# A change to a kernel

A Trainium2 kernel in Tile for eight cores. Each change is traced through the code before it is run; then its result is given, and at the end why.

## The inputs

From the reference program:

~~~python
kernel_name = 'mk_cond_resid_d2_seqx_r2_710a6b'
~~~

The reference program's inputs, by name, type and shape, before any split over the cores:

~~~text
x: bfloat16 [8, 512, 512]
cond_1024: bfloat16 [8, 512]
mask_Bx1x1xS_ff0: bfloat16 [8, 1, 1, 512]
L0_cond_c_attn_w: bfloat16 [512, 1536]
L0_cond_c_attn_b: bfloat16 [1536]
L0_cond_c_proj_w: bfloat16 [512, 512]
L0_cond_c_proj_b: bfloat16 [512]
L0_cond_uk_w: bfloat16 [512, 512]
L0_cond_uk_b: bfloat16 [512]
L0_cond_uv_w: bfloat16 [512, 512]
L0_cond_uv_b: bfloat16 [512]
L1_cond_Wx: bfloat16 [512, 512]
L1_cond_Wh: bfloat16 [512, 512]
L1_cond_b: bfloat16 [512]
~~~

## The kernel

This version passes the check below.

~~~python
import concourse.bass as bass
from concourse import mybir
from concourse.libnrt import PhysicalAddress, logical_to_physical_core_id
from concourse.masks import make_identity
from concourse.kernels.custom_comms.operand import get_peer_info
BF = mybir.dt.bfloat16
F32 = mybir.dt.float32
ACT = mybir.ActivationFunctionType
ALU = mybir.AluOpType
ENG = mybir.EngineType
RANKS = ("core_a", "core_b", "hbm")
T, D, H, HD = 512, 512, 16, 32
L = 8
C = T // L
E = 48
W = 4
V = 2
U = L // V
GROUPS = [(u, 0, E) for u in range(U)] + [(u, E, C) for u in range(U)]
def input_shard_spec():
    return {
        "x": (RANKS, None, None),
        "cond_1024": (RANKS, None),
        "mask_Bx1x1xS_ff0": (RANKS, None, None, None),
    }
def to_rank0(arm):
    first = arm.logical - arm.logical % 8
    pa = PhysicalAddress.from_phys(
        logical_to_physical_core_id(first, arm.node_id_4), node_id=arm.node_id_4
    )
    return get_peer_info(arm.pa, pa)
def from_ranks(arm):
    total = 0
    for r in range(1, 8):
        pa = PhysicalAddress.from_phys(
            logical_to_physical_core_id(arm.logical + r, arm.node_id_4), node_id=arm.node_id_4
        )
        total += bin(get_peer_info(pa, arm.pa).peer_dma_mask).count("1")
    return total
TOL2 = 2.0 ** -14
LO, HI = 1e-18, 1e18
MASK_MAX = 5000.0
class Plan:
    LAT = {"PE": 210, "ACT": 190, "DVE": 130, "POOL": 130}
    def __init__(self, rings):
        self.rings, self.tasks = rings, []
    def add(self, eng, deps, emit, take=None, free=None, at=0, bias=0):
        t = dict(eng=eng, deps=[d for d in deps if d is not None], emit=emit, take=take, free=free, at=at, bias=bias,
                 i=len(self.tasks), users=[])
        for d in t["deps"]:
            d["users"].append(t)
        self.tasks.append(t)
        return t
    def order(self):
        for t in reversed(self.tasks):
            t["tail"] = min(t["eng"].values()) + t["bias"] + max([u["tail"] + 190 for u in t["users"]], default=0)
        free = {}
        taken = {r: [] for r in self.rings}
        left, out = list(self.tasks), []
        while left:
            best = None
            for t in left:
                if any("end" not in d for d in t["deps"]):
                    continue
                ready0 = t["at"]
                if t["take"]:
                    old = taken[t["take"]]
                    n = len(old) - self.rings[t["take"]]
                    if n >= 0:
                        if "freed" not in old[n]:
                            continue
                        ready0 = max(ready0, old[n]["freed"] + 180)
                for e, dur in t["eng"].items():
                    ready = max([ready0] + [d["end"] + (self.LAT[d["on"]] if d["on"] != e else 60 if e == "DVE" else 0)
                                            for d in t["deps"]])
                    start = max(ready, free.get(e, 0))
                    key = (start + (0 if len(t["eng"]) == 1 else dur // 8), -t["tail"], t["i"])
                    if best is None or key < best[0]:
                        best = (key, t, e, start, dur)
            _, t, e, start, dur = best
            t["on"], t["start"], t["end"] = e, start, start + dur
            free[e] = t["end"]
            if t["take"]:
                taken[t["take"]].append(t)
            if t["free"] is not None:
                t["free"]["freed"] = t["end"]
            left.remove(t)
            out.append(t)
        return out
def kernel(tc, ins, outs):
    nc = tc.nc
    x, out = ins["x"], outs[0]
    scale = float(HD) ** -0.5
    with tc.sbuf_pool(name="const", bufs=1) as cp:
        with (
            tc.sbuf_pool(name="early", bufs=1) as ep,
            tc.sbuf_pool(name="work", bufs=2) as wp,
        ):
            vec = ep.tile([32, 128], BF, name="vec")
            x_sb = ep.tile([128, 4, D], BF, name="x_sb")
            wq, wk, wv, uk, uv = (ep.tile([128, 4, 512], BF, name=n) for n in ("wq", "wk", "wv", "uk", "uv"))
            wo, wx, wh = (cp.tile([128, 4, 512], BF, name=n) for n in ("wo", "wx", "wh"))
            bv = ep.tile([128, 512], BF, name="bv")
            img = ep.tile([128, 512], BF, name="img")
            ca = ins["L0_cond_c_attn_w"].rearrange("(k p) e -> p k e", p=128)
            cab = ins["L0_cond_c_attn_b"]
            rows = lambda ap, n: ap.rearrange("(r p) -> r p", r=n)
            tiled = lambda n: ins[n].rearrange("(k p) e -> p k e", p=128)
            nc.sync.dma_start(out=x_sb[:, 0, :], in_=x[0, 0:128, :])
            nc.scalar.dma_start(out=vec[0:8, :], in_=rows(cab[0:1024], 8))
            nc.sync.dma_start(out=wq[:], in_=ca[:, :, 0:512])
            nc.scalar.dma_start(out=vec[24:28, :], in_=rows(ins["mask_Bx1x1xS_ff0"][0, 0, 0, :], 4))
            nc.sync.dma_start(out=wk[:], in_=ca[:, :, 512:1024])
            nc.scalar.dma_start(out=vec[12:16, :], in_=rows(ins["L0_cond_uk_b"], 4))
            nc.scalar.dma_start(out=vec[16:20, :], in_=rows(ins["L0_cond_uv_b"], 4))
            nc.scalar.dma_start(out=vec[28:32, :], in_=rows(ins["cond_1024"][0, :], 4))
            nc.sync.dma_start(out=x_sb[:, 1, :], in_=x[0, 128:256, :])
            nc.scalar.dma_start(out=img[:], in_=ins["cond_1024"][0, :].partition_broadcast(128))
            nc.gpsimd.dma_start(out=vec[8:12, :], in_=rows(ins["L0_cond_c_proj_b"], 4))
            nc.gpsimd.dma_start(out=vec[20:24, :], in_=rows(ins["L1_cond_b"], 4))
            nc.sync.dma_start(out=uk[:], in_=tiled("L0_cond_uk_w"))
            nc.sync.dma_start(out=uv[:], in_=tiled("L0_cond_uv_w"))
            nc.sync.dma_start(out=wv[:], in_=ca[:, :, 1024:1536])
            nc.scalar.dma_start(out=bv[:], in_=cab[1024:1536].partition_broadcast(128))
            nc.sync.dma_start(out=x_sb[:, 2:4, :], in_=x[0, 256:512, :].rearrange("(b p) d -> p b d", p=128))
            nc.sync.dma_start(out=wo[:], in_=tiled("L0_cond_c_proj_w"))
            nc.sync.dma_start(out=wx[:], in_=tiled("L1_cond_Wx"))
            nc.sync.dma_start(out=wh[:], in_=tiled("L1_cond_Wh"))
            zero = ep.tile([128, 512], BF, name="zero")
            nc.vector.memset(zero[:], 0.0)
            ident = cp.tile([128, 128], BF, name="ident")
            make_identity(nc, ident[:])
            v_aug = cp.tile([128, 4, H, HD + 1], BF, name="v_aug")
            nc.gpsimd.memset(v_aug[:, :, :, HD : HD + 1], 1.0)
            bm = cp.tile([128, 4, H], BF, name="bm")
            nc.gpsimd.memset(bm[:], 1.0)
            nc.gpsimd.affine_select(out=bm[:], in_=bm[:], pattern=[[128, 4], [-32, H]],
                                    compare_op=ALU.is_ge, fill=0.0, base=0, channel_multiplier=1)
            nc.gpsimd.affine_select(out=bm[:], in_=bm[:], pattern=[[-128, 4], [32, H]],
                                    compare_op=ALU.is_ge, fill=0.0, base=31, channel_multiplier=-1)
            vi = cp.tile([H, 2, 2, 4, HD + 1], BF, name="vi")
            nc.gpsimd.memset(vi[:], 0.0)
            hot = cp.tile([H, 4, 2, 2], BF, name="hot")
            nc.gpsimd.memset(hot[:], 0.0)
            nc.gpsimd.affine_select(out=hot[:], in_=hot[:], pattern=[[-4, 4], [-2, 2], [-1, 2]],
                                    compare_op=ALU.not_equal, fill=1.0, base=0, channel_multiplier=1)
            for a in range(2):
                nc.gpsimd.tensor_copy(out=vi[:, a, :, :, HD], in_=hot[:, :, a].rearrange("p g r -> p r g"))
            st = [cp.tile([128, 4, C + 1], BF, name=f"st{i}") for i in range(W)]
            nc.gpsimd.memset(st[0][:], 0.0)
            nc.gpsimd.memset(st[1][:], 0.0)
            ones = cp.tile([128, 128], BF, name="ones")
            nc.vector.memset(ones[:], 1.0)
            mtol = cp.tile([128, 128], BF, name="mtol")
            nc.vector.memset(mtol[:], -TOL2)
            chk = cp.tile([128, 68], BF, name="chk")
            ok = cp.tile([128, 68], F32, name="ok")
            good = cp.tile([128, 68 + C - 2], F32, name="good")
            flags = cp.tile([128, 8, 1], F32, name="flags")
            flag = cp.tile([128, 1], F32, name="flag")
            bad = cp.tile([128, 1], mybir.dt.int32, name="bad")
            cols = cp.tile([128, 32], F32, name="cols")
            xT = cp.tile([128, 4, T], BF, name="xT")
            qT = cp.tile([128, 4, T], BF, name="qT")
            kT = cp.tile([128, 4, T], BF, name="kT")
            ki = cp.tile([128, 4, H], BF, name="ki")
            bmv = cp.tile([128, 4, H], BF, name="bmv")
            imgc = cp.tile([128, 8], F32, name="imgc")
            x1T = cp.tile([128, 4, U, C, V], BF, name="x1T")
            xwT = cp.tile([128, 4, U, C, V], BF, name="xwT")
            hst = cp.tile([128, 4, U, C, V], BF, name="hst")
            rz = cp.tile([128, 4, 2, 2, 4], F32, name="rz")
            Y = [cp.tile([V * (c1 - c0), 8, D], BF, name=f"Y{i}") for i, (_, c0, c1) in enumerate(GROUPS)]
            BQ, BK, BP, BUK, BUV, B1, MK, IM = (slice(4 * i, 4 * i + 4) for i in range(8))
            uvc = lambda ap: ap.rearrange("p (c u v) -> p u c v", u=U, v=V)
            def evac(eng, dst, src, b=None, n=128):
                if eng == "DVE":
                    if b is None:
                        nc.vector.tensor_copy(out=dst, in_=src)
                    else:
                        bias = cols[:, b].unsqueeze(2)
                        if len(dst.shape) == 4:
                            bias = bias.unsqueeze(3)
                        nc.vector.tensor_tensor(out=dst, in0=src, in1=bias.to_broadcast(list(dst.shape)), op=ALU.add)
                elif b is None:
                    nc.scalar.activation(out=dst, in_=src, func=ACT.Copy)
                else:
                    for m in range(4):
                        nc.scalar.activation(out=dst[:, m], in_=src[:, m], func=ACT.Identity,
                                             bias=cols[:, b.start + m : b.start + m + 1])
            ps_s = tc.psum_pool(name="ps_s", bufs=2)
            ps_a = tc.psum_pool(name="ps_a", bufs=2)
            ps_m = tc.psum_pool(name="ps_m", bufs=2)
            ALL = {ENG.PE, ENG.Activation, ENG.DVE, ENG.Pool}
            with tc.manual_schedule(engines=ALL), ps_m as pm:
                with ps_s as psS, ps_a as psA:
                    plan = Plan({"mm": 2, "s": 2, "acc": 2, "pr": 6})
                    add = plan.add
                    tl = {}
                    def mm_tile(key, shape, dt=F32):
                        tl[key] = pm.tile(shape, dt, name="mm", tag="mm")
                        return tl[key]
                    def warm():
                        p = pm.tile([128, 512], F32, name="mm", tag="mm")
                        for _ in range(8):
                            nc.tensor.matmul(p[:], lhsT=zero[:, 0:128], rhs=zero[:], start=True, stop=True)
                    def t_vectors():
                        def a(e):
                            p = mm_tile("vec", [128, 32], BF)
                            nc.tensor.transpose(p[:], vec[:], ident[0:32, 0:32])
                        def b(e):
                            nc.vector.tensor_copy(out=cols[:], in_=tl["vec"][:])
                            for i in range(W):
                                nc.vector.tensor_copy(out=st[i][:, :, 0], in_=cols[:, IM])
                        ta = add({"PE": 70}, [], a, take="mm", at=4000)
                        return add({"DVE": 340}, [ta], b, free=ta)
                    X_AT = [2600, 6600, 12500, 12500]
                    def t_xt(tb):
                        t = slice(tb * 128, tb * 128 + 128)
                        def a(e):
                            p = mm_tile(("xt", tb), [128, 4, 128], BF)
                            for k in range(4):
                                nc.tensor.transpose(p[:, k, :], x_sb[:, tb, k * 128 : k * 128 + 128], ident[:])
                        ta = add({"PE": 260}, [], a, take="mm", at=X_AT[tb])
                        return add({"DVE": 331, "ACT": 478}, [ta], lambda e: evac(e, xT[:, :, t], tl["xt", tb][:]), free=ta)
                    def t_qk(tb, w, dst, b, at, dep):
                        t = slice(tb * 128, tb * 128 + 128)
                        def a(e):
                            p = mm_tile((b.start, tb), [128, 4, 128])
                            for m in range(4):
                                for k in range(4):
                                    nc.tensor.matmul(p[:, m, :], lhsT=w[:, k, m * 128 : m * 128 + 128], rhs=xT[:, k, t],
                                                     start=(m == 0 and k == 0), stop=(k == 3), skip_group_check=True)
                        ta = add({"PE": 1060}, [dep], a, take="mm", at=at)
                        return add({"DVE": 602, "ACT": 640}, [ta, vecs], lambda e: evac(e, dst[:, :, t], tl[b.start, tb][:], b), free=ta)
                    def t_v(tb, dep):
                        t = slice(tb * 128, tb * 128 + 128)
                        def a(e):
                            p = mm_tile(("v", tb), [128, H, HD])
                            for k in range(4):
                                nc.tensor.matmul(p[:], lhsT=xT[:, k, t], rhs=wv[:, k, :], start=(k == 0), stop=(k == 3))
                        def b(e):
                            nc.vector.tensor_tensor(out=v_aug[:, tb, :, 0:HD], in0=tl["v", tb][:],
                                                    in1=bv[:].rearrange("p (h d) -> p h d", d=HD), op=ALU.add)
                        ta = add({"PE": 1060}, [dep], a, take="mm", at=11400)
                        return add({"DVE": 602}, [ta], b, free=ta)
                    def t_image():
                        last = []
                        for i, (w, b, at) in enumerate(((uk, BUK, 8200), (uv, BUV, 9800))):
                            ts = []
                            for j in range(4):
                                def a(e, w=w, i=i, j=j):
                                    junk = wp.tile([128, 512], BF, name="junk")
                                    nc.vector.tensor_tensor_reduce(
                                        out=junk[:], in0=w[:, j, :], in1=img[:], scale=1.0, scalar=0.0,
                                        op0=ALU.mult, op1=ALU.add, accum_out=imgc[:, 4 * i + j : 4 * i + j + 1])
                                ts.append(add({"DVE": 620}, [vecs], a, at=at))
                            def c(e, i=i, b=b):
                                nc.vector.tensor_tensor(out=imgc[:, 4 * i : 4 * i + 4], in0=imgc[:, 4 * i : 4 * i + 4],
                                                        in1=cols[:, b], op=ALU.add)
                                nc.vector.tensor_tensor(out=(ki, bmv)[i][:], in0=bm[:],
                                                        in1=imgc[:, 4 * i : 4 * i + 4].unsqueeze(2).to_broadcast([128, 4, H]), op=ALU.mult)
                            last.append(add({"DVE": 220}, ts, c))
                        def m(e):
                            p = mm_tile("vi", [H, 4, 2, 2, HD])
                            for g in range(4):
                                nc.tensor.matmul(p[:, g], lhsT=bmv[:, g, :], rhs=ident[:], start=(g == 0), stop=True,
                                                 skip_group_check=True)
                        def f(e):
                            for a in range(2):
                                nc.vector.tensor_copy(out=vi[:, a, :, :, 0:HD], in_=tl["vi"][:, :, a].rearrange("p g r d -> p r g d"))
                        tm = add({"PE": 260}, [last[1]], m, take="mm")
                        return last[0], add({"DVE": 662}, [tm], f, free=tm)
                    def t_image_scores(tb, q, pv):
                        t = slice(tb * 128, tb * 128 + 128)
                        def a(e):
                            p = tl["acc", tb, 0][0:H, 384:512]
                            for g in range(4):
                                nc.tensor.matmul(p, lhsT=ki[:, g, :], rhs=qT[:, g, t], start=False, stop=(g == 3),
                                                 skip_group_check=True)
                        def b(e):
                            tl["pimg", tb] = wp.tile([H, 128], BF, name="pimg", bufs=4)
                            nc.scalar.activation(out=tl["pimg", tb][:], in_=tl["acc", tb, 0][0:H, 384:512], func=ACT.Exp, scale=scale)
                        ta = add({"PE": 270}, [q, imk, pv], a)
                        return add({"ACT": 160}, [ta], b)
                    def t_unit(tb, a, j, q, k, v, first):
                        t, kk = slice(tb * 128, tb * 128 + 128), slice(j * 128, j * 128 + 128)
                        def sc(e):
                            s = tl["s", tb, a, j] = psS.tile([128, 2, 4, 128], F32, name="s")
                            for g in range(4):
                                for r in range(2):
                                    o = 32 * (2 * a + r)
                                    nc.tensor.matmul(s[:, r, g, :], lhsT=kT[o : o + 32, g, kk], rhs=qT[o : o + 32, g, t],
                                                     start=True, stop=True, skip_group_check=True)
                        def ex(e):
                            pr = tl["p", tb, a, j] = wp.tile([128, 2, 4, 128], BF, name="pr", bufs=6)
                            nc.scalar.activation(out=pr[:], in_=tl["s", tb, a, j][:], func=ACT.Exp, scale=scale,
                                                 bias=cols[:, MK.start + j : MK.start + j + 1])
                        def di(e):
                            pr = tl["p", tb, a, j]
                            nc.gpsimd.affine_select(out=pr[:], in_=pr[:], pattern=[[0, 8], [1, 128]],
                                                    compare_op=ALU.is_ge, fill=0.0, base=0, channel_multiplier=-1)
                        def pv(e):
                            if first:
                                tl["acc", tb, a] = psA.tile([128, 512], F32, name="acc")
                            o = tl["acc", tb, a][:, 0 : 8 * (HD + 1)].rearrange("p (r g d) -> p r g d", r=2, g=4)
                            for r in range(2):
                                for g in range(4):
                                    nc.tensor.matmul(o[:, r, g, :], lhsT=tl["p", tb, a, j][:, r, g, :],
                                                     rhs=v_aug[:, j, 4 * g + 2 * a + r, :],
                                                     start=(first and r == 0 and g == 0), stop=False, skip_group_check=True)
                        ts = add({"PE": 300}, [q, k], sc, take="s")
                        te = add({"ACT": 1000}, [ts], ex, take="pr", free=ts)
                        td = add({"POOL": 1040}, [te], di) if j == tb else te
                        tp = add({"PE": 300}, [td, v, prev_pv[0]], pv, take="acc" if first else None, free=te)
                        prev_pv[0] = tp
                        return tp
                    def t_finish(tb, a, acc, pvs, pimg):
                        def m(e):
                            nc.tensor.matmul(tl["acc", tb, a][:, 0 : 8 * (HD + 1)], lhsT=tl["pimg", tb][:],
                                             rhs=vi[:, a].rearrange("p r g d -> p (r g d)"),
                                             start=False, stop=True, skip_group_check=True)
                        def n(e):
                            if ("ctx", tb) not in tl:
                                tl["ctx", tb] = wp.tile([128, 4, 2, 2, HD], BF, name="ctx")
                            o = tl["acc", tb, a][:, 0 : 8 * (HD + 1)].rearrange("p (r g d) -> p r g d", r=2, g=4)
                            nc.vector.reciprocal(out=rz[:, tb, a], in_=o[:, :, :, HD])
                            nc.vector.tensor_tensor(out=tl["ctx", tb][:, :, a].rearrange("p g r d -> p r g d"), in0=o[:, :, :, 0:HD],
                                                    in1=rz[:, tb, a].unsqueeze(3).to_broadcast([128, 2, 4, HD]), op=ALU.mult)
                        tm = add({"PE": 135}, [pvs, pimg, imv], m)
                        return add({"DVE": 500}, [tm], n, free=acc)
                    def t_flip(tb, deps):
                        def m(e):
                            p = mm_tile(("ct", tb), [128, 4, 128], BF)
                            for g in range(4):
                                nc.tensor.transpose(p[:, g, :], tl["ctx", tb][:, g].rearrange("p a r d -> p (a r d)"), ident[:])
                        def n(e):
                            tl["cT", tb] = wp.tile([128, 4, 128], BF, name="ctxT")
                            evac(e, tl["cT", tb][:], tl["ct", tb][:])
                        tm = add({"PE": 260}, deps, m, take="mm")
                        return add({"DVE": 331, "ACT": 478}, [tm], n, free=tm)
                    def t_proj(tb, dep):
                        cc = slice(tb * 16, tb * 16 + 16)
                        def m(e):
                            p = mm_tile(("pp", tb), [128, 4, U, 16 * V])
                            for m in range(4):
                                o = p[:, m].rearrange("p u (c v) -> p u c v", v=V)
                                for k in range(4):
                                    nc.tensor.matmul(o, lhsT=wo[:, k, m * 128 : m * 128 + 128], rhs=uvc(tl["cT", tb][:, k, :]),
                                                     start=(m == 0 and k == 0), stop=(k == 3), skip_group_check=True)
                        def xb(e):
                            b = tl["xb", tb] = wp.tile([128, 4, 128], F32, name="xb", bufs=4)
                            nc.gpsimd.tensor_tensor(out=b[:], in0=xT[:, :, tb * 128 : tb * 128 + 128],
                                                    in1=cols[:, BP].unsqueeze(2).to_broadcast([128, 4, 128]), op=ALU.add)
                        def ev(e):
                            for m in range(4):
                                nc.vector.tensor_tensor(out=x1T[:, m, :, cc, :],
                                                        in0=tl["pp", tb][:, m].rearrange("p u (c v) -> p u c v", v=V),
                                                        in1=uvc(tl["xb", tb][:, m]), op=ALU.add)
                        tx = add({"POOL": 1000}, [xts[tb], vecs], xb)
                        tm = add({"PE": 1060}, [dep], m, take="mm", at=14500)
                        return add({"DVE": 780}, [tm, tx], ev, free=tm)
                    def t_xw(tb, dep):
                        cc = slice(tb * 16, tb * 16 + 16)
                        def m(e):
                            p = mm_tile(("pw", tb), [128, 4, U, 16 * V])
                            for m in range(4):
                                for k in range(4):
                                    nc.tensor.matmul(p[:, m], lhsT=wx[:, k, m * 128 : m * 128 + 128],
                                                     rhs=x1T[:, k, :, cc, :].rearrange("p u c v -> p u (c v)"),
                                                     start=(m == 0 and k == 0), stop=(k == 3), skip_group_check=True)
                        tm = add({"PE": 1060}, [dep], m, take="mm", at=16500)
                        dst = xwT[:, :, :, cc, :].rearrange("p m u c v -> p m u (c v)")
                        return add({"DVE": 602, "ACT": 640}, [tm, vecs], lambda e: evac(e, dst, tl["pw", tb][:], B1), free=tm)
                    def before(w, s, k, c0, c1):
                        return st[w][:, k, c0:c1] if s == 0 else hst[:, k, (s - 1) // V, c0:c1, (s - 1) % V]
                    def after(w, s, km, c0, c1):
                        if s == L - 1 and w < W - 1:
                            return st[w + 1][:, km, c0 + 1 : c1 + 1]
                        return hst[:, km, s // V, c0:c1, s % V]
                    def t_step0(s, dep):
                        def m(e):
                            p = mm_tile(("h", s), [128, 4, E])
                            nc.tensor.matmul(p[:], lhsT=ident[:], rhs=xwT[:, :, s // V, 0:E, s % V], start=True, stop=False,
                                             skip_group_check=True)
                            for k in range(4):
                                for m in range(4):
                                    nc.tensor.matmul(p[:, m], lhsT=wh[:, k, m * 128 : m * 128 + 128], rhs=before(0, s, k, 0, E),
                                                     start=False, stop=(k == 3), skip_group_check=True)
                        def n(e):
                            nc.scalar.activation(out=after(0, s, slice(0, 4), 0, E), in_=tl["h", s][:], func=ACT.Tanh)
                        tm = add({"PE": 620}, dep, m, take="mm", at=18500)
                        return add({"ACT": 220}, [tm], n, free=tm)
                    warm()
                    vecs = t_vectors()
                    prev_pv = [None]
                    xts = [t_xt(tb) for tb in range(4)]
                    qs = [t_qk(tb, wq, qT, BQ, 4300, xts[tb]) for tb in range(4)]
                    ks = [t_qk(tb, wk, kT, BK, 5900, xts[tb]) for tb in range(4)]
                    vs = [t_v(tb, xts[tb]) for tb in range(4)]
                    imk, imv = t_image()
                    xws = []
                    for tb in range(4):
                        halves = []
                        for a in range(2):
                            pvs = [t_unit(tb, a, j, qs[tb], ks[j], vs[j], j == tb) for j in [tb, *range(tb)]]
                            if a == 0:
                                isc = t_image_scores(tb, qs[tb], pvs[0])
                            halves.append(t_finish(tb, a, pvs[0], pvs[-1], isc))
                        x1 = t_proj(tb, t_flip(tb, halves))
                        xws.append(t_xw(tb, x1))
                        if tb == E // 16 - 1:
                            last = list(xws)
                            for s in range(L):
                                last = [t_step0(s, last)]
                    for t in plan.order():
                        t["emit"](t["on"])
                def turn(g, src, p, k):
                    u, c0, c1 = GROUPS[g]
                    nc.tensor.matmul(p[0 : V * (c1 - c0), k, :], lhsT=src[:, k, u, c0:c1, :].rearrange("p c v -> p (c v)"), rhs=ident[:],
                                     start=(k == 0), stop=True, skip_group_check=True)
                NE, NL = E - 1, C - E - 1
                n_chk = 68 + NE + NL
                pchk = pm.tile([128, n_chk], F32, name="mm", tag="mm")
                def in_range():
                    rzf = rz[:].rearrange("p t a r g -> p (t a r g)")
                    nc.vector.tensor_scalar(out=ok[:, 0:64], in0=rzf, scalar1=LO, scalar2=None, op0=ALU.is_ge)
                    nc.vector.scalar_tensor_tensor(out=ok[:, 0:64], in0=rzf, scalar=HI, in1=ok[:, 0:64], op0=ALU.is_le, op1=ALU.mult)
                    nc.vector.tensor_scalar(out=ok[:, 64:68], in0=cols[:, MK], scalar1=MASK_MAX, scalar2=None, op0=ALU.is_le)
                    nc.vector.tensor_scalar(out=chk[:], in0=ok[:], scalar1=-1.0, scalar2=1.0, op0=ALU.mult, op1=ALU.add)
                    nc.tensor.matmul(pchk[:, 0:68], lhsT=ones[:], rhs=chk[:], start=True, stop=True, skip_group_check=True)
                def squares(name, end, start, n):
                    d, d2, e2 = (cp.tile([128, 4, n], t, name=name + i) for i, t in (("d", F32), ("d2", BF), ("e2", BF)))
                    nc.vector.tensor_tensor(out=d[:], in0=end, in1=start, op=ALU.subtract)
                    nc.vector.tensor_tensor(out=e2[:], in0=end, in1=end, op=ALU.mult)
                    nc.vector.tensor_tensor(out=d2[:], in0=d[:], in1=d[:], op=ALU.mult)
                    return d2, e2
                def meet(d2, e2, c0, n):
                    for v, w in ((e2, mtol), (d2, ones)):
                        for k in range(4):
                            nc.tensor.matmul(pchk[:, c0 : c0 + n], lhsT=w[:], rhs=v[:, k, :], start=False, stop=(v is d2 and k == 3),
                                             skip_group_check=True)
                    nc.vector.tensor_scalar(out=good[:, c0 : c0 + n], in0=pchk[:, c0 : c0 + n], scalar1=0.0, scalar2=None, op0=ALU.is_le)
                with tc.psum_pool(name="ps_h", bufs=2) as ph:
                    steps = [(w, s) for w in range(1, W) for s in range(L)]
                    halves = {}
                    def span(w):
                        return (E, C) if w == W - 1 else (0, C)
                    def open_step(w, s):
                        c0, c1 = span(w)
                        halves[w, s] = [ph.tile([128, 2, C], F32, name=f"ph{i}") for i in range(2)]
                        for i in range(2):
                            nc.tensor.matmul(halves[w, s][i][:, :, c0:c1], lhsT=ident[:], rhs=xwT[:, 2 * i : 2 * i + 2, s // V, c0:c1, s % V],
                                             start=True, stop=False, skip_group_check=True)
                    py = {}
                    x1n = [ep.tile([y.shape[0], 4, 128], F32, name=f"x1n{g}") for g, y in enumerate(Y)]
                    def piece(g, src, k):
                        if k == 0:
                            py[g] = ph.tile([128, 4, 128], F32, name="py")
                        turn(g, src, py[g], k)
                        n = Y[g].shape[0]
                        if k == 3 and src is x1T:
                            nc.vector.tensor_copy(out=x1n[g][:], in_=py[g][0:n])
                        elif k == 3 or (g == 2 * U - 1 and src is hst and k == 1):
                            ks = slice(0, 4) if g < 2 * U - 1 else slice(k - 1, k + 1)
                            nc.vector.tensor_tensor(out=Y[g][:, 0, :].rearrange("p (k d) -> p k d", d=128)[:, ks], in0=py[g][0:n, ks],
                                                    in1=x1n[g][:, ks], op=ALU.add)
                    todo = [(0, g, x1T, k) for g in range(2 * U) for k in range(4)]
                    for g in range(2 * U):
                        end = (W - 2 + g // U) * L + V * (g % U) + V - 1 - L
                        todo += [(end + 1, g, hst, k) for k in range(4)]
                    def fill(i, n):
                        for _ in range(n):
                            ready = [t for t in todo if t[0] <= i]
                            if ready:
                                t = ready[0]
                                todo.remove(t)
                                piece(*t[1:])
                    open_step(1, 0)
                    in_range()
                    for i, (w, s) in enumerate(steps):
                        c0, c1 = span(w)
                        hv = halves.pop((w, s))
                        def mms(*mk):
                            for m, k in mk:
                                nc.tensor.matmul(hv[m // 2][:, m % 2, c0:c1], lhsT=wh[:, k, m * 128 : m * 128 + 128],
                                                 rhs=before(w, s, k, c0, c1), start=False, stop=(k == 3), skip_group_check=True)
                        mms((0, 0), (0, 1), (1, 0), (1, 1), (2, 0), (2, 1))
                        mms((0, 2), (0, 3), (1, 2), (1, 3))
                        nc.scalar.activation(out=after(w, s, slice(0, 2), c0, c1), in_=hv[0][:, :, c0:c1], func=ACT.Tanh)
                        mms((3, 0), (3, 1), (2, 2), (2, 3), (3, 2), (3, 3))
                        nc.scalar.activation(out=after(w, s, slice(2, 4), c0, c1), in_=hv[1][:, :, c0:c1], func=ACT.Tanh)
                        if i + 1 < len(steps):
                            open_step(*steps[i + 1])
                        fill(i, 3)
                        if (w, s) == (W - 2, L - 1):
                            nc.vector.tensor_copy(out=hst[:, :, U - 1, 0:E, V - 1], in_=st[W - 1][:, :, 1 : E + 1])
                        if (w, s) == (W - 1, 1):
                            je = squares("je", st[W - 1][:, :, 1 : NE + 1], st[W - 2][:, :, 1 : NE + 1], NE)
                        if (w, s) == (W - 1, 4):
                            meet(*je, 68, NE)
                            nc.vector.tensor_scalar(out=good[:, 0:68], in0=pchk[:, 0:68], scalar1=0.0, scalar2=None, op0=ALU.is_le)
                    fill(len(steps), len(todo))
                    meet(*squares("jl", hst[:, :, U - 1, E : C - 1, V - 1], st[W - 1][:, :, E + 1 : C], NL), 68 + NE, NL)
                    nc.vector.tensor_reduce(out=flag[:], in_=good[:], axis=mybir.AxisListType.X, op=ALU.min)
        rowsv = out.rearrange("b (c u v) d -> u c v b d", u=U, v=V)
        NG = len(GROUPS)
        def collect(first):
            shared = [y[:, 1:8, :] for y in Y] + ([flags[:]] if first else [])
            with tc.collective(replica_groups=[list(range(8))], shared_outs=shared, sems=NG + first) as cc:
                def send_flag():
                    if first:
                        inc.append(cc.remote_dma_broadcast_einops(flags[:], flag[:], remote_sem=cc.sems[NG], repeat="R p f -> S p R f"))
                inc = []
                for arm in tc.SwitchCoreId([ENG.Pool, ENG.SP], n=256):
                    if arm.logical % 8:
                        to = to_rank0(arm)
                        for i in range(NG):
                            cc.remote_dma(Y[i][:, arm.logical % 8, :], Y[i][:, 0, :], remote_sem=cc.sems[i],
                                          pid=to.peer_pid, routing_id=to.peer_routing_id, dma_engine_mask=to.peer_dma_mask)
                        send_flag()
                    else:
                        if first:
                            send_flag()
                        else:
                            cc.wait_entry_barrier(synchronizes=[])
                        for i, (u, c0, c1) in enumerate(GROUPS):
                            cc.wait_inc(cc.sems[i], from_ranks(arm), acquire=[Y[i][:, 1:8, :]])
                            for v in range(V):
                                nc.sync.dma_start(out=rowsv[u, c0:c1, v], in_=Y[i][:].rearrange("(c v) b d -> v c b d", v=V)[v])
                if first:
                    cc.wait_inc(cc.sems[NG], inc[0], acquire=[flags[:]])
        collect(True)
        nc.vector.tensor_reduce(out=flag[:], in_=flags[:].rearrange("p r f -> p (r f)"), axis=mybir.AxisListType.X, op=ALU.min)
        nc.vector.tensor_scalar(out=bad[:], in0=flag[:], scalar1=0.5, scalar2=None, op0=ALU.is_lt)
        redo = nc.values_load(bad[0:1, 0:1], min_val=0, max_val=1)
        with tc.If(redo > 0, preferred_fallthrough_block=False):
            with (
                tc.sbuf_pool(name="lp", bufs=2) as lp,
                tc.sbuf_pool(name="l1", bufs=1) as l1,
                tc.psum_pool(name="lq", bufs=1) as lq,
            ):
                mrow = l1.tile([128, T], BF, name="mrow")
                nc.sync.dma_start(out=mrow[:], in_=ins["mask_Bx1x1xS_ff0"][0, 0, 0, :].partition_broadcast(128))
                keep = l1.tile([128, 7 * 128], BF, name="keep")
                nc.gpsimd.memset(keep[:], 1.0)
                nc.gpsimd.affine_select(out=keep[:], in_=keep[:], pattern=[[-1, 7 * 128]], compare_op=ALU.is_ge, fill=0.0,
                                        base=3 * 128, channel_multiplier=1)
                vimg = l1.tile([128, D], F32, name="vimg")
                dv = l1.tile([128, 4, 128], BF, name="dv")
                pvi = lq.tile([128, D], F32, name="big", tag="big")
                for g in range(4):
                    nc.vector.tensor_scalar(out=dv[:, g, :], in0=ident[:], scalar1=imgc[:, 4 + g : 5 + g], scalar2=None, op0=ALU.mult)
                    nc.tensor.matmul(pvi[:, g * 128 : g * 128 + 128], lhsT=ones[:], rhs=dv[:, g, :], start=(g == 0), stop=True,
                                     skip_group_check=True)
                nc.vector.tensor_copy(out=vimg[:], in_=pvi[:])
                with tc.For_i(0, 4, 1) as tb:
                    t = bass.ds(tb * 128, 128)
                    cut = bass.ds(384 - tb * 128, T)
                    qt = lp.tile([128, 4, 128], BF, name="qt")
                    nc.vector.tensor_copy(out=qt[:], in_=qT[:, :, t])
                    kp = lp.tile([128, T], F32, name="kp")
                    nc.vector.tensor_copy(out=kp[:], in_=keep[:, cut])
                    fl = lp.tile([128, T], F32, name="fl")
                    nc.vector.tensor_scalar(out=fl[:], in0=kp[:], scalar1=-1.0, scalar2=10000.0, op0=ALU.add, op1=ALU.mult)
                    nc.vector.tensor_tensor(out=fl[:], in0=fl[:], in1=mrow[:], op=ALU.add)
                    cx = lp.tile([128, D], BF, name="cx")
                    with tc.For_i(0, 4, 1) as g:
                      qg = lp.tile([128, 128], BF, name="qg")
                      nc.vector.tensor_copy(out=qg[:], in_=qt[:, bass.ds(g, 1), :].rearrange("p a q -> p (a q)"))
                      kg = lp.tile([128, T], BF, name="kg")
                      nc.vector.tensor_copy(out=kg[:], in_=kT[:, bass.ds(g, 1), :].rearrange("p a q -> p (a q)"))
                      kig = lp.tile([128, 1], BF, name="kig")
                      nc.vector.tensor_copy(out=kig[:], in_=imgc[:, bass.ds(g, 1)])
                      for i in range(4):
                        o = 32 * i
                        hs = bass.ds(g * 128 + o, HD)
                        s = lq.tile([128, T], F32, name="s")
                        nc.tensor.matmul(s[:], lhsT=qg[o : o + 32, :], rhs=kg[o : o + 32, :], start=True, stop=True)
                        si = lq.tile([128, 1], F32, name="si")
                        nc.tensor.matmul(si[:], lhsT=qg[o : o + 32, :], rhs=kig[o : o + 32, :], start=True, stop=True)
                        sb = lp.tile([128, T + 1], F32, name="sb")
                        nc.vector.tensor_scalar(out=sb[:, 0:1], in0=si[:], scalar1=scale, scalar2=None, op0=ALU.mult)
                        nc.vector.scalar_tensor_tensor(out=sb[:, 1 : T + 1], in0=s[:], scalar=scale, in1=kp[:], op0=ALU.mult, op1=ALU.mult)
                        nc.vector.tensor_tensor(out=sb[:, 1 : T + 1], in0=sb[:, 1 : T + 1], in1=fl[:], op=ALU.add)
                        mx = lp.tile([128, 1], F32, name="mx")
                        nc.vector.tensor_reduce(out=mx[:], in_=sb[:], axis=mybir.AxisListType.X, op=ALU.max)
                        nc.vector.tensor_scalar(out=mx[:], in0=mx[:], scalar1=-1.0, scalar2=None, op0=ALU.mult)
                        pb = lp.tile([128, T + 1], BF, name="pb")
                        z = lp.tile([128, 1], F32, name="z")
                        nc.scalar.activation(out=pb[:], in_=sb[:], func=ACT.Exp, bias=mx[:], accum_out=z[:])
                        nc.vector.reciprocal(out=z[:], in_=z[:])
                        p0 = lp.tile([128, 1], F32, name="p0")
                        nc.vector.tensor_copy(out=p0[:], in_=pb[:, 0:1])
                        pt = lq.tile([128, 4, 128], BF, name="pt")
                        for j in range(4):
                            nc.tensor.transpose(pt[:, j, :], pb[:, 1 + 128 * j : 129 + 128 * j], ident[:])
                        ptb = lp.tile([128, 4, 128], BF, name="ptb")
                        nc.vector.tensor_copy(out=ptb[:], in_=pt[:])
                        o_ = lq.tile([128, HD], F32, name="o")
                        for j in range(4):
                            nc.tensor.matmul(o_[:], lhsT=ptb[:, j, :], rhs=v_aug[:, j, bass.ds(g * 4 + i, 1), 0:HD].rearrange("p a d -> p (a d)"), start=(j == 0), stop=(j == 3))
                        co = lp.tile([128, HD], F32, name="co")
                        nc.vector.scalar_tensor_tensor(out=co[:], in0=vimg[:, hs], scalar=p0[:], in1=o_[:],
                                                       op0=ALU.mult, op1=ALU.add)
                        nc.vector.tensor_scalar(out=cx[:, hs], in0=co[:], scalar1=z[:], scalar2=None, op0=ALU.mult)
                    pt = lq.tile([128, 4, 128], BF, name="pt")
                    for g in range(4):
                        nc.tensor.transpose(pt[:, g, :], cx[:, g * 128 : g * 128 + 128], ident[:])
                    cT = lp.tile([128, 4, 128], BF, name="cT")
                    nc.vector.tensor_copy(out=cT[:], in_=pt[:])
                    xr = lp.tile([128, 4, 128], BF, name="xr")
                    nc.vector.tensor_copy(out=xr[:], in_=xT[:, :, t])
                    xp = lp.tile([128, 4, U, 16, V], F32, name="xp")
                    for m in range(4):
                        nc.vector.tensor_copy(out=xp[:, m], in_=uvc(xr[:, m, :]))
                    x1 = lp.tile([128, 4, U, 16, V], BF, name="x1")
                    for m in range(4):
                        p = lq.tile([128, U, 16, V], F32, name="big", tag="big")
                        for k in range(4):
                            nc.tensor.matmul(p[:], lhsT=wo[:, k, m * 128 : m * 128 + 128], rhs=uvc(cT[:, k, :]), start=(k == 0), stop=(k == 3))
                        nc.vector.scalar_tensor_tensor(out=x1[:, m].rearrange("p u c v -> p (u c v)"), in0=p[:].rearrange("p u c v -> p (u c v)"),
                                                       scalar=cols[:, BP.start + m : BP.start + m + 1],
                                                       in1=xp[:, m].rearrange("p u c v -> p (u c v)"), op0=ALU.add, op1=ALU.add)
                    nc.vector.tensor_copy(out=x1T[:, :, :, bass.ds(tb * 16, 16), :].rearrange("p m u c v -> p m u (c v)"),
                                          in_=x1[:].rearrange("p m u c v -> p m u (c v)"))
                    for m in range(4):
                        p = lq.tile([128, U, 16, V], F32, name="big", tag="big")
                        for k in range(4):
                            nc.tensor.matmul(p[:], lhsT=wx[:, k, m * 128 : m * 128 + 128], rhs=x1[:, k], start=(k == 0), stop=(k == 3))
                        nc.vector.tensor_scalar(out=xwT[:, m, :, bass.ds(tb * 16, 16), :].rearrange("p u c v -> p u (c v)"),
                                                in0=p[:].rearrange("p u c v -> p u (c v)"),
                                                scalar1=cols[:, B1.start + m : B1.start + m + 1], scalar2=None, op0=ALU.add)
                nc.vector.memset(st[0][:], 0.0)
                nc.vector.tensor_copy(out=st[0][:, :, 0], in_=cols[:, IM])
                hA = l1.tile([128, 4, C], BF, name="hA")
                hB = l1.tile([128, 4, C], BF, name="hB")
                with tc.For_i(0, C, 1):
                    nc.vector.tensor_copy(out=hB[:], in_=st[0][:, :, 0:C])
                    with tc.For_i(0, U, 1) as u:
                        for v, (h0, h1) in enumerate(((hB, hA), (hA, hB))):
                            p = lq.tile([128, 4, C], F32, name="big", tag="big")
                            nc.tensor.matmul(p[:], lhsT=ident[:], rhs=xwT[:, :, bass.ds(u, 1), :, v].rearrange("p m u c -> p m (u c)"),
                                             start=True, stop=False, skip_group_check=True)
                            for k in range(4):
                                for m in range(4):
                                    nc.tensor.matmul(p[:, m], lhsT=wh[:, k, m * 128 : m * 128 + 128], rhs=h0[:, k, :],
                                                     start=False, stop=(k == 3), skip_group_check=True)
                            nc.scalar.activation(out=h1[:], in_=p[:], func=ACT.Tanh)
                            nc.vector.tensor_copy(out=hst[:, :, bass.ds(u, 1), :, v].rearrange("p m u c -> p m (u c)"), in_=h1[:])
                    nc.vector.tensor_copy(out=st[0][:, :, 1 : C + 1], in_=hB[:])
                yr = l1.tile([128, U, D], BF, name="yr")
                with tc.For_i(0, U, 1) as u:
                    p = lq.tile([128, 4, 128], F32, name="big", tag="big")
                    for k in range(4):
                        for src in (x1T, hst):
                            nc.tensor.matmul(p[:, k, :], lhsT=src[:, k, bass.ds(u, 1), :, :].rearrange("p u c v -> p (u c v)"), rhs=ident[:],
                                             start=(k == 0 and src is x1T), stop=(src is hst), skip_group_check=True)
                    nc.vector.tensor_copy(out=yr[:, bass.ds(u, 1), :].rearrange("p u d -> p (u d)"), in_=p[:].rearrange("p k d -> p (k d)"))
                for i, (u, c0, c1) in enumerate(GROUPS):
                    nc.vector.tensor_copy(out=Y[i][:, 0, :], in_=yr[V * c0 : V * c1, u, :])
            collect(False)
~~~

## The check

Each version is built for the chip and then run in the instruction-level simulator with its race detector on. The run must end, and the outputs must be finite and agree with the reference within bounds. A version can fail by a data race, a semaphore race, a deadlock, NaN or inf, wrong values, a read of memory that it has not written, or a refusal by the build. The simulator fills memory that was never written with NaN and refuses most reads of bytes that still belong to an earlier tile. Tile gives a tile its slot at its first write; tiles of one tag take their slots in the order in which the code first writes them, while other ready work may be reordered; a deadlock over slots is found when the kernel is built. The race detector takes semaphore waits and drains, with what follows from them, as order. Queue order serves between TensorE's matmuls and transposes, except in the row-tile case below; on another engine it does not order a compute instruction's write after an earlier compute instruction's read, whatever the distance. It also counts as data races, when nothing orders them, two engines on one PSUM bank and 32-partition quadrant, reads included; two matmuls from different row tiles of one tiling mode into one bank and quadrant; and two Pool instructions in which different Q7 cores both read or both write the same 16 partitions, the cores being counted from each operand's start partition. A wait on an engine's compute instruction covers its earlier compute instructions. Most reads of SBUF or PSUM bytes last written under another tensor's name are refused, padding included.

## Change 1, to the kernel above

~~~diff
--- before.py
+++ after.py
@@ -169,8 +169,10 @@
             x1T = cp.tile([128, 4, U, C, V], BF, name="x1T")
             xwT = cp.tile([128, 4, U, C, V], BF, name="xwT")
             hst = cp.tile([128, 4, U, C, V], BF, name="hst")
+            nc.gpsimd.memset(hst[:, :, U - 1, E:C, V - 1], 0.0)
             rz = cp.tile([128, 4, 2, 2, 4], F32, name="rz")
-            Y = [cp.tile([V * (c1 - c0), 8, D], BF, name=f"Y{i}") for i, (_, c0, c1) in enumerate(GROUPS)]
+            Yt = [cp.tile([128, 8, D], BF, name=f"Y{i}") for i in range(len(GROUPS))]
+            Y = [t[V * c0 : V * c1] for t, (_, c0, c1) in zip(Yt, GROUPS)]
             BQ, BK, BP, BUK, BUV, B1, MK, IM = (slice(4 * i, 4 * i + 4) for i in range(8))
             uvc = lambda ap: ap.rearrange("p (c u v) -> p u c v", u=U, v=V)
             def evac(eng, dst, src, b=None, n=128):
@@ -415,9 +417,8 @@
                                 last = [t_step0(s, last)]
                     for t in plan.order():
                         t["emit"](t["on"])
-                def turn(g, src, p, k):
-                    u, c0, c1 = GROUPS[g]
-                    nc.tensor.matmul(p[0 : V * (c1 - c0), k, :], lhsT=src[:, k, u, c0:c1, :].rearrange("p c v -> p (c v)"), rhs=ident[:],
+                def turn(u, src, p, k):
+                    nc.tensor.matmul(p[:, k, :], lhsT=src[:, k, u, :, :].rearrange("p c v -> p (c v)"), rhs=ident[:],
                                      start=(k == 0), stop=True, skip_group_check=True)
                 NE, NL = E - 1, C - E - 1
                 n_chk = 68 + NE + NL
@@ -453,19 +454,20 @@
                             nc.tensor.matmul(halves[w, s][i][:, :, c0:c1], lhsT=ident[:], rhs=xwT[:, 2 * i : 2 * i + 2, s // V, c0:c1, s % V],
                                              start=True, stop=False, skip_group_check=True)
                     py = {}
-                    x1n = [ep.tile([y.shape[0], 4, 128], F32, name=f"x1n{g}") for g, y in enumerate(Y)]
+                    x1n = [ep.tile([128, 4, 128], F32, name=f"x1n{u}") for u in range(U)]
                     def piece(g, src, k):
+                        u, c0, c1 = GROUPS[g]
                         if k == 0:
                             py[g] = ph.tile([128, 4, 128], F32, name="py")
-                        turn(g, src, py[g], k)
-                        n = Y[g].shape[0]
+                        turn(u, src, py[g], k)
+                        r = slice(V * c0, V * c1)
                         if k == 3 and src is x1T:
-                            nc.vector.tensor_copy(out=x1n[g][:], in_=py[g][0:n])
+                            nc.vector.tensor_copy(out=x1n[u][:], in_=py[g][:])
                         elif k == 3 or (g == 2 * U - 1 and src is hst and k == 1):
                             ks = slice(0, 4) if g < 2 * U - 1 else slice(k - 1, k + 1)
-                            nc.vector.tensor_tensor(out=Y[g][:, 0, :].rearrange("p (k d) -> p k d", d=128)[:, ks], in0=py[g][0:n, ks],
-                                                    in1=x1n[g][:, ks], op=ALU.add)
-                    todo = [(0, g, x1T, k) for g in range(2 * U) for k in range(4)]
+                            nc.vector.tensor_tensor(out=Y[g][:, 0, :].rearrange("p (k d) -> p k d", d=128)[:, ks], in0=py[g][r, ks],
+                                                    in1=x1n[u][r, ks], op=ALU.add)
+                    todo = [(0, u, x1T, k) for u in range(U) for k in range(4)]
                     for g in range(2 * U):
                         end = (W - 2 + g // U) * L + V * (g % U) + V - 1 - L
                         todo += [(end + 1, g, hst, k) for k in range(4)]
~~~

### Trace

1. Hunks in order.
 - Hunk 1a: `nc.gpsimd.memset(hst[:, :, U - 1, E:C, V - 1], 0.0)` is a new Pool write of `hst[:, :, 3, 48:64, 1]`, before the manual schedule.
 - Hunk 1b: the `Yt` tiles take 128 partitions. `Y[i]` becomes a slice of one: partitions 0:96 for groups 0..3, 96:128 for groups 4..7.
 - Hunk 2: `turn` takes `u` and transposes all 64x2 rows into all 128 partitions of a `py` bank.
 - Hunk 3: `x1n` has four tiles instead of eight, `piece` picks rows `r`, and `todo` has 16 x1T entries instead of 32.

2. Memset operand. It is bf16 in SBUF: 128 partitions, then 4 steps of U*C*V = 512 elements, then 16 steps of 2. Pool may write SBUF, and PSUM is not involved. The neighbouring Pool memsets also start at partition 0, so each Q7 core keeps to its own 16 partitions. Its only later overlapping writer in the main path is ACT at (w, s) = (3, 7), through `hst[:, km, s // V, c0:c1, s % V]` with 48:64. That is a tracked write after write in program order, for which Tile makes the semaphores.

3. Does the wider `turn` read `hst` bytes nobody wrote? Hand run of readiness: `end = (W - 2 + g // U) * L + V * (g % U) + V - 1 - L`.
 - g=0: end = 16+0+1-8 = 9, ready at i=10. Index 9 is (w=2, s=1).
 - g=2: end = 13, ready at 14, after (2, 5).
 - g=3: end = 15, ready at 16, after (2, 7).
 - g=4: end = 24+0+1-8 = 17, ready at 18.
 - g=7: end = 23, ready at 24.
 For w=2, `span` gives (0, 64), so steps s=0..6 fill all 64 columns of u=0..2, and of u=3 at v=0. At s=7 with w=2, `after` goes to `st[3]`, and the copy fills only `hst[:, :, U - 1, 0:E, V - 1]`. Columns 48:64 at u=3, v=1 are therefore unwritten when g=3 is read at i=16. Exactly those 4x16 cells are what hunk 1a zeroes, so no NaN reaches the array.

4. Could neighbouring rows contaminate good ones? In `matmul(p[:, k, :], lhsT=..., rhs=ident[:])` output row 2c+v is the K-sum of column (c, v) against identity. Rows are independent; the extra rows stay finite and unused.

5. Do the selected rows hold the right generation? The backlog is shorter now, so `fill(i, 3)` must be run again. The 16 x1T pieces go out at i=0..4 (15) and i=5 (1). Nothing is ready at i=6..9. At i=10 come g=0 k=0..2, at i=11 k=3, at i=12 and 13 g=1, at i=16 and 17 g=3. At i=18 and 19 comes g=4. Groups 0..3 use c 0:48, which w=3 never writes because its span is (48, 64). At i=16 the g=3 pieces follow the DVE copy made after `fill(15, 3)`, so they see the new value. Group 4 runs after (3, 1) wrote u=0, v=1 for 48:64. Group 7 runs in the final `fill`, after (3, 7) replaced the zeros. The right values are read in every case, even with the earlier issue.

6. ACT writes `hst` 48:64 during w=3 while early pieces read whole u blocks. At i=17, g=3 k=3 reads u=3, and ACT first writes u=3 at (3, 6), i=22. PE read then ACT write is a tracked dependency across engines, and its order follows the program, so there is no cycle.

7. PSUM. `py` stays `[128, 4, 128]` fp32, 4*128*4 = 2048 bytes, one bank. Tags ph0, ph1 and py at two buffers give 6 banks, and mm adds 2, for 8, unchanged. `start=(k == 0)` clears the bits over the bank in all four quadrants, as output now covers 128 partitions; k=1..3 find clear bits in their own columns and overwrite.
 Group 7 reads `py[g][r, ks]` at k=1 and PE then writes k=2 into the same bank. DVE is in quadrant 3 and PE writes every quadrant, so an unordered pair would collide. Tile's bank-level dependency tracking serialises accesses of two engines to one bank, and the write at k=2 gets a wait on the DVE read. No second row tile is involved: K is 128.

8. Slots. A `py` tile is first written at k=0 and last read at k=3; groups never interleave, since `ready[0]` follows list order and each group's k's are adjacent and become ready together. Two slots rotate without an open third tile. `todo.remove(t)` meets distinct first fields or the same source object, so no tile comparison decides it.

9. DVE operands. For g≥4, `r` is 96:128. `Y[g][:, 0, :]` begins at partition 96 of `Yt`, `py[g][r, ks]` at 96, and `x1n[u][r, ks]` at 96. All three align and have 32 partitions. For g<4 they start at 0 with 96 partitions. Only one input is in SBUF and one in PSUM, so the two-SBUF-input quadrant hang the Trainium skill describes for VectorE does not arise. Shapes are [n, 4, 128] on all sides, or [32, 2, 128] for g=7.

10. Who writes `x1n[u]`? Piece (u, x1T, 3) copies all of `py[u]`, 128 rows, by i=5; groups u and u+4 both read it later. x1T is complete across all c after the plan's four `t_proj` calls. The x1T call passes u as g, and `GROUPS[u]` for u=0..3 returns that same u.

11. Space. Each `Yt` tile costs 8*512*2 = 8192 bytes per partition, eight of them 64 KiB. The old ones cost as much if a short tile reserves its bytes on every partition. If the allocator packed short tiles, up to 32 KiB could be new. A rough total is 111 KiB const, 35 early and 27 work, about 173 KiB against about 208. `x1n` falls from 16 to 8 KiB. It fits either way.

12. Collective. `Y[i][:, 1:8, :]`, `Y[i][:, 0, :]` and `Y[i][:]` now index an access pattern rather than a tile; the code elsewhere slices and rearranges such patterns (`o[:, r, g, :]`). Sender and receiver use the same partitions, 96:128 for late groups. The waited count is `from_ranks(arm)`, from engine masks alone, so the row position does not enter. In `rearrange("(c v) b d -> v c b d", v=V)[v]` the partitions start at 96+v with step 2 for 16 of c, and partition remains dim 0. How `shared_outs` treats a pattern not starting at partition 0 is not printed; nothing shown restricts it.

13. Fallback: `out=Y[i][:, 0, :], in_=yr[V * c0 : V * c1, u, :]` now maps 96:128 to 96:128. The operand is legal and its values unchanged. That path rewrites `hst` whole before reading it.

14. Weighing. The riskiest new access is the full-width read of `hst[:, k, 3]` for g=3 at i=16; the memset line closes it cell for cell. Residual doubt lies in collective handling of partition-sliced patterns, an unseen part. The forecast is a pass.

Verdict before the run: it passes the check (chance of passing: 87 in 100).

### Result

The version passed the check.

## Why change 1 passed

A near version read memory that it had not written, or went out of bounds:

~~~text
concourse.bass_interp.WorkerFailure: Worker process crashed during simulation: 1 (exit code 1), 2 (exit code 1), 3 (exit code 1), 4 (exit code 1), 5 (exit code 1), 6 (exit code 1), 7 (exit code 1), 8 (exit code 1)
Worker 1 raised RuntimeError: Attempt to read data for sbuf tensor hst_182 (id: 45) accessed memory that's partially uninitialized
(The other workers' errors are in this exception's `raised`, and on stderr.)
~~~

From that version to this one:

~~~diff
--- before.py
+++ after.py
@@ -170,4 +170,5 @@
             xwT = cp.tile([128, 4, U, C, V], BF, name="xwT")
             hst = cp.tile([128, 4, U, C, V], BF, name="hst")
+            nc.gpsimd.memset(hst[:, :, U - 1, E:C, V - 1], 0.0)
             rz = cp.tile([128, 4, 2, 2, 4], F32, name="rz")
             Yt = [cp.tile([128, 8, D], BF, name=f"Y{i}") for i in range(len(GROUPS))]
~~~

The pass hung most on the widened `turn`. It reads `src[:, k, u, :, :]`, all 64 columns of both v, where the old one read only `c0:c1`.

For g=3 the four `hst` pieces become ready at i=16. By then wave w=2 has finished, but its step s=7 goes through `after` to `st[w + 1]`. Only `hst[:, :, U - 1, 0:E, V - 1]` is filled, by the DVE copy after `fill` at i=15. Columns 48:64 of u=3, v=1 get their real value at (3, 7), i=23. The memset supplies those cells at i=16.

The near version differs by that line alone. All eight of its workers crashed, and the one error printed, worker 1's, is "Attempt to read data for sbuf tensor hst_182". The message does not name the instruction; likely it is the g=3, k=0 matmul. The deciding rule is the stated check's: a version can fail by a read of memory that it has not written, as by this read of `hst`. The starting kernel was protected because group 3 read columns 0:48.

The zeros do no harm. Output row 2c+v depends on its own column alone, and group 3 keeps rows 0:96. Group 7 reads rows 96:128 in the last `fill`, after (3, 7). By the same arithmetic, unwritten bytes would have landed in discarded rows on a chip (not run).

The trace in hindsight. Step 3 decided it: it found the 4x16 cells per partition unwritten at i=16 and tied them to the memset, as the near version's message bears out. The recounts agree: 16 x1T pieces end at i=5, g=0 is ready at 10, g=3 at 16, g=4 at 18; PSUM has 6 + 2 = 8 banks.

Step 12 rested on the unprinted handling of `shared_outs`; the pass shows that the build and simulator accept slices starting at partition 96. Step 11's allocator doubt does not matter, since the build fitted. Neither says anything about a chip.

To carry over. When a change widens a read from a column range to a whole block, list for the first trip that reads it which writer has filled each added column, including steps whose output goes to another buffer. Then check separately that the added output rows are discarded.
